# A change to a kernel

A Trainium2 kernel in raw Bass. Each change is traced through the code before it is run; then its result is given, and at the end why.

## The inputs

From the reference program:

~~~python
kernel_name = 'mk_seq_preln_d1_jaxref_r4_85e362'
_drawn_inputs = setup_inputs
def setup_inputs(seed: int=0):
    np.random.seed(seed)
    _w = jnp.asarray
    def _L0_attn_setup():
        import jax, jax.numpy as jnp
        import numpy as np
        B, S, D, H = (2, 512, 256, 16)
        HD = D // H
        key = jax.random.key(seed)
        ks = jax.random.split(key, 5)
        return {'x': jax.random.normal(ks[0], (B, S, D), dtype=jnp.float32), 'qkv_w': jax.random.normal(ks[1], (3 * D, D), dtype=jnp.float32) * (1.0 / np.sqrt(D)), 'qkv_b': jax.random.normal(ks[2], (3 * D,), dtype=jnp.float32) * 0.02, 'proj_w': jax.random.normal(ks[3], (D, D), dtype=jnp.float32) * (1.0 / np.sqrt(D)), 'proj_b': jax.random.normal(ks[4], (D,), dtype=jnp.float32) * 0.02}
    _L0_attn_in = _L0_attn_setup()
    def _L0_ffn_setup():
        import jax, jax.numpy as jnp
        import numpy as np
        FP8_MAX = 448.0
        key = jax.random.key(seed)
        k_x, k_w, k_b = jax.random.split(key, 3)
        B, S, IN, OUT = (4, 2048, 256, 256)
        x = jax.random.normal(k_x, (B, S, IN), dtype=jnp.float32)
        w_fp32 = jax.random.normal(k_w, (OUT, IN), dtype=jnp.float32)
        weight_fp8 = w_fp32.astype(jnp.float8_e4m3fn).astype(jnp.float32)
        bias = jax.random.normal(k_b, (OUT,), dtype=jnp.float32)
        input_scale = jnp.ones((1,), dtype=jnp.float32)
        weight_scale = jnp.ones((1,), dtype=jnp.float32)
        return {'x': x, 'weight_fp8': weight_fp8, 'bias': bias, 'input_scale': input_scale, 'weight_scale': weight_scale}
    _L0_ffn_in = _L0_ffn_setup()
    _d = {'L0_attn_x': _L0_attn_in['x'], 'L0_attn_qkv_w': _L0_attn_in['qkv_w'], 'L0_attn_qkv_b': _L0_attn_in['qkv_b'], 'L0_attn_proj_w': _L0_attn_in['proj_w'], 'L0_attn_proj_b': _L0_attn_in['proj_b'], 'L0_ffn_weight_fp8': _L0_ffn_in['weight_fp8'], 'L0_ffn_bias': _L0_ffn_in['bias'], 'L0_ffn_input_scale': _L0_ffn_in['input_scale'], 'L0_ffn_weight_scale': _L0_ffn_in['weight_scale']}
    _x0 = _d['L0_attn_x']
    _d['L0_attn_x'] = jax.random.normal(jax.random.fold_in(jax.random.key(seed), 1), (16, 512, 256), dtype=_x0.dtype)
    del _x0
    return _d
def setup_inputs(seed=0):
    import zlib
    import numpy as np
    out = dict(_drawn_inputs(seed))
    spreads = {}
    factors = {}
    for name, (base, spread) in spreads.items():
        noise = np.random.default_rng([zlib.crc32(name.encode()), seed]).standard_normal(out[name].shape)
        drawn = base * np.exp(spread * noise) if base else spread * noise
        out[name] = jnp.asarray(drawn.astype(out[name].dtype))
    for name, factor in factors.items():
        out[name] = (out[name] * factor).astype(out[name].dtype)
    return out
~~~

## The kernel

This version passes the check below. Parts that the changes do not touch are left out, as marked.

~~~python
from contextlib import ExitStack
import concourse.bass as bass
from concourse import mybir
F32 = mybir.dt.float32
BF16 = mybir.dt.bfloat16
U32 = mybir.dt.uint32
ALU = mybir.AluOpType
ACT = mybir.ActivationFunctionType
AX_X = mybir.AxisListType.X
P = 128
B, S, D, H = 16, 512, 256, 16
HD = D // H
SCALE = float(HD) ** -0.5
EPS = 1e-5
NJ = S // P
NC = D // P
HT = P // HD
NT = H // HT
Q_PARTS = [0, 0, 1, 0, 2, 1]
K_PARTS = [0, 1, 0, 2, 0, 1]
KR = HD * len(Q_PARTS)
KM = KR + 3
VW = 32
FP8_MAX = 448.0
FP8_MIN_NORMAL = 2.0 ** -6
FP8_ROUND = 1.5 * 2.0 ** 20
EXPONENT = 0x7F800000
STEPS = 32
UNITS = STEPS // 4
NSLOT = B + 3
LOOP_FROM, LOOP_TO = 4, 14
def block_kernel(nc, x, qkv_wT, qk_bT, v_bT, proj_wT, proj_b, lin_wT, lin_b, in_scale, w_scale, eye, out):
    x_d = x.rearrange("b (p j) d -> b p j d", j=NJ)
    out_d = out.rearrange("b (p j) d -> b p j d", j=NJ)
    with ExitStack() as ctx:
        def sb(name, shape, dt=F32):
            return ctx.enter_context(nc.sbuf_tensor(name, shape, dt))
        def ps(name, shape):
            return ctx.enter_context(nc.psum_tensor(name, shape, F32))
        def sem(name):
            return ctx.enter_context(nc.semaphore(name))
        wqkv = sb("wqkv", [P, NC, 3 * D])
        wproj = sb("wproj", [P, NC, D])
        wlin = sb("wlin", [P, NC, D])
        wlin_rest = sb("wlin_rest", [P, NC, D])
        wlin_p = sb("wlin_p", [P, 3, NC, D], BF16)
        b_qk = sb("b_qk", [P, 2 * NT])
        b_v = sb("b_v", [P, NT])
        b_v_rep = sb("b_v_rep", [P, NT, P])
        b_proj = sb("b_proj", [P, D])
        b_lin = sb("b_lin", [P, D])
        s_in = sb("s_in", [P, 1])
        s_w = sb("s_w", [P, 1])
        s_inv = sb("s_inv", [P, 1])
        ident = sb("ident", [P, P])
        ident_b = sb("ident_b", [P, P], BF16)
        half_neg = sb("half_neg", [P, NJ])
# ... lines 58 to 61 left out
        ve1 = sb("ve1", [P, NJ])
        rs1 = sb("rs1", [P, NJ])
        xn = sb("xn", [P, NJ, D])
        xnT = sb("xnT", [P, NC, S])
        parts = sb("parts", [P, 2 * NT, 3, S], BF16)
        whole = sb("whole", [P, 2, S])
        rest = sb("rest", [P, 2, S])
        qs = [sb(f"qs{i}", [P, H, S], BF16) for i in range(2)]
        ks = [sb(f"ks{i}", [P, H, S], BF16) for i in range(2)]
        vt = [sb(f"vt{i}", [P, NJ, H, VW]) for i in range(2)]
# ... lines 72 to 74 left out
        pt = [sb(f"pt{i}", [P, 4, 2, S]) for i in range(2)]
        ot = sb("ot", [P, S // 32, 32])
        rden = sb("rden", [P, S // 32])
        on = sb("on", [P, S // 32, 32])
        oT = sb("oT", [P, NT, S])
        xres = sb("xres", [P, NJ, D])
        h = sb("h", [P, NJ, D])
        hb = sb("hb", [P, NJ, D])
        st2 = sb("st2", [P, NJ, 6])
        mv2 = sb("mv2", [P, NJ, 2])
        nm2 = sb("nm2", [P, NJ])
        ve2 = sb("ve2", [P, NJ])
        rs2 = sb("rs2", [P, NJ])
        hn = sb("hn", [P, NJ, D])
        cr = sb("cr", [P, NJ, D])
        hq = sb("hq", [P, NJ, D], BF16)
        hqT = sb("hqT", [P, NC, S], BF16)
        y = sb("y", [P, NJ, D])
        ps_t = ps("ps_t", [P, 2, S])
        ps_s = ps("ps_s", [P, 2, 2, S])
        ps_o = ps("ps_o", [P, S])
        ps_m = ps("ps_m", [P, S])
        consts = sem("consts")
        const_v = sem("const_v")
        bias_done = sem("bias_done")
        ones = sem("ones")
        x_in = [sem(f"x_in{i}") for i in range(2)]
        xr_in = sem("xr_in")
        stacked = [[sem(f"stacked{t}{i}") for i in range(2)] for t in range(NT)]
        rows_in = [sem(f"rows_in{t}") for t in range(NT)]
        stored = sem("stored")
# ... lines 106 to 108 left out
        v_done = sem("v_done")
# ... lines 110 to 113 left out
        proj_done = sem("proj_done")
        xq_done = sem("xq_done")
        lin_done = sem("lin_done")
        xnT_ready = sem("xnT_ready")
        part1 = sem("part1")
        whole_ready = sem("whole_ready")
        v_ready = sem("v_ready")
        exp_done = sem("exp_done")
# ... lines 122 to 133 left out
        oT_ready = sem("oT_ready")
        h_ready = sem("h_ready")
# ... lines 136 to 138 left out
        y_ready = sem("y_ready")
        half_set = sem("half_set")
        rs1_ready = sem("rs1_ready")
        xn_ready = sem("xn_ready")
        rest_ready = sem("rest_ready")
        part2 = sem("part2")
        part3 = sem("part3")
        res_ready = sem("res_ready")
        rs2_pow = sem("rs2_pow")
        rs2_ready = sem("rs2_ready")
        hn_ready = sem("hn_ready")
        hb_ready = sem("hb_ready")
        sum_c = sem("sum_c")
        hq_ready = sem("hq_ready")
        def past(count):
            return not isinstance(count, int) or count > 0
        def run_slots(eng, slot):
            def present(u):
                return lambda behind: 0 <= u - behind < B
            for u in range(LOOP_FROM):
                slot(u, u % 2, present(u))
            with eng.Fori(0, (LOOP_TO - LOOP_FROM) // 2) as i:
                for half in range(2):
                    slot(i * 2 + (LOOP_FROM + half), half, lambda behind: True)
            for u in range(LOOP_TO, NSLOT):
                slot(u, u % 2, present(u))
        block = ctx.enter_context(nc.Block())
        @block.sync
        def _(sp):
            sp.dma_start(xin[0][:], x_d[0]).then_inc(x_in[0], 16)
            for dst, src in ((wqkv[:], qkv_wT.rearrange("(c p) e -> p c e", p=P)),
                             (ident[:], eye), (b_qk[:], qk_bT),
                             (b_v[:], v_bT),
                             (wproj[:], proj_wT.rearrange("(c p) e -> p c e", p=P)),
                             (wlin[:], lin_wT.rearrange("(c p) e -> p c e", p=P)),
                             (b_proj[:], proj_b.partition_broadcast(P)),
                             (b_lin[:], lin_b.partition_broadcast(P)),
                             (s_in[:], in_scale.partition_broadcast(P)),
                             (s_w[:], w_scale.partition_broadcast(P))):
                sp.dma_start(dst, src).then_inc(consts, 16)
            def settled():
                sp.sem_inc(met, 1)
# ... lines 181 to 184 left out
                sp.dma_start(xin[par][:], x_d[bass.ds(b, 1)].rearrange("a p j d -> (a p) j d")).then_inc(x_in[par], 16)
            def reload(b, par):
                if past(b):
                    sp.wait_ge(h_ready, 2 * b)
                settled()
                sp.dma_start(xres[:], x_d[bass.ds(b, 1)].rearrange("a p j d -> (a p) j d")).then_inc(xr_in, 16)
            def stack(b, par, t):
# ... lines 192 to 206 left out
            def store(b, par):
                sp.wait_ge(y_ready, 2 * b + 2)
                settled()
                sp.dma_start(out_d[bass.ds(b, 1)].rearrange("a p j d -> (a p) j d"), y[:]).then_inc(stored, 16)
            def slot(u, par, present):
                if present(-1):
                    load(u + 1, 1 - par)
                if present(2):
                    rows(u - 2, par, 1)
                    reload(u - 2, par)
                if present(0):
                    stack(u, par, 0)
                if present(1):
                    rows(u - 1, 1 - par, 0)
                if present(3):
                    store(u - 3, 1 - par)
                if present(0):
                    stack(u, par, 1)
# ... lines 225 to 227 left out
        def _(pe):
            bank_user = [None, 0, 0]
            def take_bank(u, name, n, behind):
                last, m, b = bank_user[0], bank_user[1], u - bank_user[2]
                if last in ("transpose_x", "project_qk", "project_v"):
                    reader, value = {"transpose_x": (xnT_ready, 2 * b), "project_qk": (whole_ready, 4 * b),
                                     "project_v": (v_ready, 2 * b)}[last]
                    pe.wait_ge(reader, value + m + 1)
                elif last == "transpose_max":
                    pe.wait_ge(nmax_split, 8 * b + 4 * m + 2)
                elif last == "project_out":
                    pe.wait_ge(h_ready, 2 * b + m + 1)
                elif last == "transpose_hq":
                    pe.wait_ge(hqT_ready, b + 1)
                elif last == "linear":
                    pe.wait_ge(y_ready, 2 * b + m + 1)
                bank_user[:] = [name, n, behind]
            def transpose_x(u, c):
                take_bank(u, "transpose_x", c, 0)
                pe.wait_ge(xn_ready, u + 1)
# ... lines 248 to 250 left out
            def project_qk(u, n):
                take_bank(u, "project_qk", n, 0)
                if n == 0:
                    pe.wait_ge(xnT_ready, 2 * u + 2)
                first = (n % 2) * D + (n // 2) * P
                for c in range(NC):
                    last = nc.tensor.matmul(ps_m[:], wqkv[:, c, first:first + P], xnT[:, c, :],
                                            start=(c == 0), stop=(c == NC - 1))
                last.then_inc(qk_done, 1)
            def project_v(u, half):
                take_bank(u, "project_v", half, 1)
                for j in range(2):
                    tok = slice((2 * half + j) * P, (2 * half + j + 1) * P)
                    for c in range(NC):
                        last = nc.tensor.matmul(ps_m[:, j * D:(j + 1) * D], xnT[:, c, tok], wqkv[:, c, 2 * D:3 * D],
                                                start=(c == 0), stop=(c == NC - 1))
                last.then_inc(v_done, 1)
            def transpose_max(u, t, behind):
                take_bank(u, "transpose_max", t, behind)
                pe.wait_ge(max_done, STEPS * (u - behind) + (t + 1) * STEPS // 2)
                nc.tensor.transpose(ps_m[0:HT * NJ, 0:P], mx[:, t, :], ident[:]).then_inc(mt_done, 1)
            def project_out(u, half):
                take_bank(u, "project_out", half, 3)
                if half == 0:
                    pe.wait_ge(oT_ready, NT * (u - 3) + NT)
                for j in range(2):
                    tok = slice((2 * half + j) * P, (2 * half + j + 1) * P)
                    for t in range(NT):
                        last = nc.tensor.matmul(ps_m[:, j * D:(j + 1) * D], oT[:, t, tok], wproj[:, t, :],
                                                start=(t == 0), stop=(t == NT - 1))
                last.then_inc(proj_done, 1)
            def transpose_hq(u):
                take_bank(u, "transpose_hq", 0, 3)
                pe.wait_ge(hq_ready, u - 3 + 1)
                psb = ps_m[:].bitcast(BF16)
                for c in range(NC):
                    for j in range(NJ):
                        last = nc.tensor.transpose(psb[:, c * S + j * P:c * S + (j + 1) * P],
                                                   hq[:, j, c * P:(c + 1) * P], ident_b[:])
                last.then_inc(xq_done, 1)
            def linear(u, half):
                take_bank(u, "linear", half, 3)
                if half == 0:
                    pe.wait_ge(hqT_ready, u - 3 + 1)
                for j in range(2):
# ... lines 296 to 302 left out
            def scores_t(b, par, s, a):
                n, i = s // 4, s % 4
                t, odd, kp = n // 4, n // 2 % 2, n % 2
                head = HT * t + 2 * i + odd
                if s in (0, STEPS // 2) and a == 0:
                    pe.wait_ge(rows_in[t], 48 * b + 48)
                if past(2 * STEPS * b + 2 * s + a - 1):
                    pe.wait_ge(exp_done, 2 * STEPS * b + 2 * s + a - 1)
                keys = slice((2 * kp + a) * P, (2 * kp + a + 1) * P)
                nc.tensor.matmul(ps_t[:, a, :], ks[par][0:KM, head, keys], qs[par][0:KM, head, :],
# ... lines 313 to 373 left out
                        scores_t(u - 2, par, s, 1)
                    if present(1):
                        scores(u - 1, 1 - par, s, 1)
            pe.wait_ge(consts, 160)
            pe.wait_ge(const_v, 7)
            for t in range(NT):
                last = nc.tensor.matmul(ps_m[:, 0:D], b_v_rep[:, t, :], wproj[:, t, :],
                                        start=(t == 0), stop=(t == NT - 1))
            last.then_inc(bias_done, 1)
            pe.wait_ge(const_v, 8)
            run_slots(pe, slot)
        @block.scalar
        def _(act):
            def exps(b, s, a):
                n, i = s // 4, s % 4
                if i == 0 and a == 0 and past(UNITS * b + n - 1):
                    act.wait_ge(pv_done, UNITS * b + n - 1)
                act.wait_ge(st_done, 2 * (STEPS * b + s) + a + 1)
                nc.scalar.activation(pt[n % 2][:, i, a, :], ps_t[:, a, :], ACT.Exp, scale=SCALE).then_inc(exp_done, 1)
            def copy_v(b, par, half):
                act.wait_ge(v_done, 2 * b + half + 1)
                if past(UNITS * (b - 1)):
                    act.wait_ge(pv_done, UNITS * (b - 1))
                nc.scalar.copy(vt[par][:, 2 * half:2 * half + 2, :, 0:HD],
                               ps_m[:].rearrange("p (j h e) -> p j h e", j=2, h=H)).then_inc(v_ready, 1)
            def copy_xnT(b, c):
                act.wait_ge(xt_done, 2 * b + c + 1)
                if past(b):
                    act.wait_ge(v_done, 2 * b)
                nc.scalar.copy(xnT[:, c, :], ps_m[:]).then_inc(xnT_ready, 1)
            def copy_qk(b, par, n):
                t, bias = n // 2, b_qk[:, (n % 2) * NT + n // 2:(n % 2) * NT + n // 2 + 1]
                act.wait_ge(qk_done, 4 * b + n + 1)
                if past(b):
                    act.wait_ge(stacked[t][1 - par], 96 * (b - 2 + par) + 192)
                nc.scalar.activation(parts[:, n, 0, :], ps_m[:], ACT.Identity, bias=bias).then_inc(part1, 1)
                if past(4 * b + n - 1):
                    act.wait_ge(rest_ready, 4 * b + n - 1)
                nc.scalar.activation(whole[:, n % 2, :], ps_m[:], ACT.Identity, bias=bias).then_inc(whole_ready, 1)
            def copy_hqT(b):
                act.wait_ge(xq_done, b + 1)
                if past(b):
                    act.wait_ge(lin_done, 2 * b)
                nc.scalar.copy(hqT[:].rearrange("p c n -> p (c n)"), ps_m[:].bitcast(BF16)).then_inc(hqT_ready, 1)
            def slot(u, par, present):
                for s in range(STEPS):
                    if present(2):
                        exps(u - 2, s, 0)
                    if s in (5, 7) and present(1):
                        copy_v(u - 1, 1 - par, s // 2 - 2)
                    if s in (13, 15) and present(0):
                        copy_xnT(u, s // 2 - 6)
                    if s in (17, 19) and present(0):
                        copy_qk(u, par, s // 2 - 8)
                    if s in (23, 25) and present(0):
                        copy_qk(u, par, s // 2 - 9)
                    if s == 27 and present(3):
                        copy_hqT(u - 3)
                    if present(2):
                        exps(u - 2, s, 1)
            act.wait_ge(consts, 160)
            run_slots(act, slot)
        @block.vector
        def _(dve):
            dve.memset(ks[0][96:KM, :, :], 1.0).then_inc(ones, 1)
            dve.memset(ks[1][96:KM, :, :], 1.0).then_inc(ones, 1)
            dve.memset(vt[0][:], 1.0).then_inc(ones, 1)
            dve.memset(vt[1][:], 1.0).then_inc(ones, 1)
            dve.memset(half_neg[:], -0.5).then_inc(half_set, 1)
            dve.wait_ge(ones, 4)
            dve.wait_ge(consts, 160)
            dve.tensor_copy(ident_b[:], ident[:]).then_inc(const_v, 1)
            dve.reciprocal(s_inv[:], s_in[:]).then_inc(const_v, 1)
            dve.tensor_scalar(wlin_rest[:], wlin[:], s_w[:, 0:1], None, ALU.mult).then_inc(const_v, 1)
            dve.wait_ge(const_v, 3)
            dve.tensor_copy(wlin_p[:, 0], wlin_rest[:]).then_inc(const_v, 1)
            dve.wait_ge(const_v, 4)
            dve.tensor_tensor(wlin[:], wlin_rest[:], wlin_p[:, 0], ALU.subtract).then_inc(const_v, 1)
            dve.wait_ge(const_v, 5)
            dve.tensor_copy(wlin_p[:, 1], wlin[:]).then_inc(ones, 1)
            dve.wait_ge(ones, 5)
            dve.tensor_tensor(wlin_p[:, 2], wlin[:], wlin_p[:, 1], ALU.subtract).then_inc(const_v, 1)
            dve.tensor_copy(b_v_rep[:], b_v[:].unsqueeze(2).to_broadcast([P, NT, P])).then_inc(const_v, 1)
            dve.wait_ge(bias_done, 1)
            dve.tensor_tensor(b_proj[:], ps_m[:, 0:D], b_proj[:], ALU.add).then_inc(const_v, 1)
            def maxima(b, s):
                t = s // (STEPS // 2)
                if s in (0, STEPS // 2) and past(NT * (b - 1) + t + 1):
# ... lines 462 to 522 left out
                                  ALU.mult).then_inc(on_ready, 1)
            def out_back(b, t):
                dve.wait_ge(on_ready, 4 * b + 2 * t + 2)
                if past(b):
                    dve.wait_ge(proj_done, 2 * b)
                dve.transpose(oT[:, t, :], on[:].rearrange("p a c -> p (a c)")).then_inc(oT_ready, 1)
            def add_residual(b, half):
                dve.wait_ge(proj_done, 2 * b + half + 1)
                if half == 0:
                    dve.wait_ge(res_ready, b + 1)
                    if past(b):
                        dve.wait_ge(hb_ready, b)
                tok = slice(2 * half, 2 * half + 2)
                dve.tensor_tensor(h[:, tok, :].rearrange("p j d -> p (j d)"), ps_m[:],
                                  xres[:, tok, :].rearrange("p j d -> p (j d)"), ALU.add).then_inc(h_ready, 1)
# ... lines 538 to 546 left out
            def finish_linear(b, half):
                dve.wait_ge(lin_done, 2 * b + half + 1)
                if half == 0:
                    dve.wait_ge(hb_ready, b + 1)
                    if past(b):
                        dve.wait_ge(stored, 16 * b)
                tok = slice(2 * half, 2 * half + 2)
                dve.scalar_tensor_tensor(out=y[:, tok, :].rearrange("p j d -> p (j d)"), in0=ps_m[:],
                                         scalar=s_in[:, 0:1], in1=hb[:, tok, :].rearrange("p j d -> p (j d)"),
                                         op0=ALU.mult, op1=ALU.add).then_inc(y_ready, 1)
            def slot(u, par, present):
                for s in range(STEPS):
# ... lines 559 to 595 left out
                            out_divide(u - 2, s // 8 - 1)
                        if s == 22:
                            out_back(u - 2, 0)
            run_slots(dve, slot)
        @block.gpsimd
        def _(pool):
            def settled():
                pool.sem_inc(met, 1)
# ... lines 604 to 611 left out
                    last = pool.tensor_scalar(xn[:, j, :], xin[par][:, j, :], nm1[:, j:j + 1], rs1[:, j:j + 1],
                                              ALU.add, ALU.mult)
                last.then_inc(xn_ready, 1)
            def add_bias(b):
                pool.wait_ge(xr_in, 16 * b + 16)
                pool.tensor_tensor(xres[:], xres[:], b_proj[:].unsqueeze(1).to_broadcast([P, NJ, D]),
                                   ALU.add).then_inc(res_ready, 1)
            def split(b, par, n):
                pool.wait_ge(whole_ready, 4 * b + n + 1)
                if past(4 * b + n - 1):
                    pool.wait_ge(part3, 4 * b + n - 1)
                pool.tensor_tensor(rest[:, n % 2, :], whole[:, n % 2, :], parts[:, n, 0, :],
                                   ALU.subtract).then_inc(rest_ready, 1)
                pool.wait_ge(rest_ready, 4 * b + n + 1)
                if past(b):
                    pool.wait_ge(stacked[n // 2][1 - par], 96 * (b - 2 + par) + 192)
                settled()
                pool.tensor_scalar(parts[:, n, 1, :], rest[:, n % 2, :], 1.0, 0.0, ALU.mult,
                                   ALU.add).then_inc(part2, 1)
                pool.wait_ge(part2, 4 * b + n + 1)
                pool.tensor_tensor(parts[:, n, 2, :], rest[:, n % 2, :], parts[:, n, 1, :],
                                   ALU.subtract).then_inc(part3, 1)
            def layernorm_h(b):
                pool.wait_ge(ln2_ready, 2 * b + 2)
                pool.tensor_tensor(rs2[:], ve2[:], half_neg[:], ALU.pow).then_inc(rs2_pow, 1)
                pool.wait_ge(rs2_pow, b + 1)
                settled()
                pool.tensor_scalar(rs2[:], rs2[:], s_inv[:, 0:1], 0.0, ALU.mult, ALU.add).then_inc(rs2_ready, 1)
                pool.wait_ge(rs2_ready, b + 1)
                settled()
                for j in range(NJ):
                    last = pool.tensor_scalar(hn[:, j, :], h[:, j, :], nm2[:, j:j + 1], rs2[:, j:j + 1],
                                              ALU.add, ALU.mult)
                last.then_inc(hn_ready, 1)
            def add_linear_bias(b):
                pool.wait_ge(h_ready, 2 * b + 2)
                if past(b):
                    pool.wait_ge(y_ready, 2 * b)
                pool.tensor_tensor(hb[:], h[:], b_lin[:].unsqueeze(1).to_broadcast([P, NJ, D]),
                                   ALU.add).then_inc(hb_ready, 1)
            def round_fp8(b):
                pool.wait_ge(round_c, b + 1)
                pool.tensor_tensor(hn[:], hn[:], cr[:], ALU.add).then_inc(sum_c, 1)
                pool.wait_ge(sum_c, b + 1)
                if past(b):
                    pool.wait_ge(xq_done, b)
                pool.tensor_tensor(hq[:], hn[:], cr[:], ALU.subtract).then_inc(hq_ready, 1)
            def slot(u, par, present):
                if present(0):
                    layernorm_x(u, par)
                if present(3):
                    add_bias(u - 3)
                    layernorm_h(u - 3)
                    add_linear_bias(u - 3)
                if present(0):
                    split(u, par, 0)
                if present(3):
                    round_fp8(u - 3)
                if present(0):
                    for n in range(1, 4):
                        split(u, par, n)
            pool.wait_ge(half_set, 1)
            pool.wait_ge(const_v, 8)
            run_slots(pool, slot)
def kernel(L0_attn_x, L0_attn_qkv_w, L0_attn_qkv_b, L0_attn_proj_w, L0_attn_proj_b,
           L0_ffn_weight_fp8, L0_ffn_bias, L0_ffn_input_scale, L0_ffn_weight_scale):
    import numpy as np
# ... lines 679 to 684 left out
        qk_bT=np.asarray(L0_attn_qkv_b)[order[:2 * D]].reshape(2 * NT, P).T,
        v_bT=np.asarray(L0_attn_qkv_b)[2 * D:].reshape(NT, P).T,
        proj_wT=np.asarray(L0_attn_proj_w).T, proj_b=L0_attn_proj_b,
        lin_wT=np.asarray(L0_ffn_weight_fp8).T, lin_b=L0_ffn_bias,
        in_scale=L0_ffn_input_scale, w_scale=L0_ffn_weight_scale,
        eye=np.eye(P, dtype=np.float32)).items()}
    nc = bacc.Bacc("TRN2", target_bir_lowering=False, num_devices=1)
    arrays = {f"in_{k}": np.ascontiguousarray(v) for k, v in a.items()}
    args = [nc.dram_tensor(k, v.shape, mybir.dt.from_np(v.dtype), kind="ExternalInput").ap()
            for k, v in arrays.items()]
    out = nc.dram_tensor("out_0", (B, S, D), F32, kind="ExternalOutput").ap()
# ... lines 696 to 699 left out
~~~

## The check

Each version is built for the chip and then run in the instruction-level simulator with its race detector on. The run must end, and the outputs must be finite and agree with the reference within bounds. A version can fail by a data race, a semaphore race, a deadlock, NaN or inf, wrong values, a read of memory that it has not written, or a refusal by the build. The simulator fills memory that was never written with NaN and refuses most reads of bytes that still belong to an earlier tile.

## Change 1, to the kernel above

~~~diff
--- before.py
+++ after.py
@@ -3,6 +3,7 @@
 from concourse import mybir
 F32 = mybir.dt.float32
 BF16 = mybir.dt.bfloat16
+F32R = mybir.dt.float32r
 U32 = mybir.dt.uint32
 ALU = mybir.AluOpType
 ACT = mybir.ActivationFunctionType
@@ -18,6 +19,7 @@
 NT = H // HT
 Q_PARTS = [0, 0, 1, 0, 2, 1]
 K_PARTS = [0, 1, 0, 2, 0, 1]
+PAIRS = [(0, 0), (0, 1), (1, 0)]
 KR = HD * len(Q_PARTS)
 KM = KR + 3
 VW = 32
@@ -39,14 +41,11 @@
             return ctx.enter_context(nc.psum_tensor(name, shape, F32))
         def sem(name):
             return ctx.enter_context(nc.semaphore(name))
-        wqkv = sb("wqkv", [P, NC, 3 * D])
-        wproj = sb("wproj", [P, NC, D])
-        wlin = sb("wlin", [P, NC, D])
-        wlin_rest = sb("wlin_rest", [P, NC, D])
+        wqkv_p = sb("wqkv_p", [P, 2, NC, 3 * D], F32R)
+        wproj_p = sb("wproj_p", [P, 2, NC, D], F32R)
         wlin_p = sb("wlin_p", [P, 3, NC, D], BF16)
         b_qk = sb("b_qk", [P, 2 * NT])
         b_v = sb("b_v", [P, NT])
-        b_v_rep = sb("b_v_rep", [P, NT, P])
         b_proj = sb("b_proj", [P, D])
         b_lin = sb("b_lin", [P, D])
         s_in = sb("s_in", [P, 1])
@@ -62,10 +61,10 @@
         ve1 = sb("ve1", [P, NJ])
         rs1 = sb("rs1", [P, NJ])
         xn = sb("xn", [P, NJ, D])
-        xnT = sb("xnT", [P, NC, S])
+        xnT = sb("xnT", [P, S])
+        xnT_p = sb("xnT_p", [P, 2, NC, S], F32R)
         parts = sb("parts", [P, 2 * NT, 3, S], BF16)
         whole = sb("whole", [P, 2, S])
-        rest = sb("rest", [P, 2, S])
         qs = [sb(f"qs{i}", [P, H, S], BF16) for i in range(2)]
         ks = [sb(f"ks{i}", [P, H, S], BF16) for i in range(2)]
         vt = [sb(f"vt{i}", [P, NJ, H, VW]) for i in range(2)]
@@ -76,28 +75,36 @@
         ot = sb("ot", [P, S // 32, 32])
         rden = sb("rden", [P, S // 32])
         on = sb("on", [P, S // 32, 32])
-        oT = sb("oT", [P, NT, S])
+        oT = sb("oT", [P, S])
+        oT_p = sb("oT_p", [P, 2, NT, S], F32R)
         xres = sb("xres", [P, NJ, D])
         h = sb("h", [P, NJ, D])
-        hb = sb("hb", [P, NJ, D])
         st2 = sb("st2", [P, NJ, 6])
         mv2 = sb("mv2", [P, NJ, 2])
         nm2 = sb("nm2", [P, NJ])
         ve2 = sb("ve2", [P, NJ])
         rs2 = sb("rs2", [P, NJ])
         hn = sb("hn", [P, NJ, D])
-        cr = sb("cr", [P, NJ, D])
+        cr = xres
         hq = sb("hq", [P, NJ, D], BF16)
         hqT = sb("hqT", [P, NC, S], BF16)
-        y = sb("y", [P, NJ, D])
+        room = pt[0][:].rearrange("p i a n -> p (i a n)")
+        wqkv = room[:, 0:NC * 3 * D].rearrange("p (c e) -> p c e", c=NC)
+        wproj = room[:, NC * 3 * D:NC * 4 * D].rearrange("p (c e) -> p c e", c=NC)
+        wlin = room[:, NC * 4 * D:NC * 5 * D].rearrange("p (c e) -> p c e", c=NC)
+        wlin_rest = room[:, NC * 5 * D:NC * 6 * D].rearrange("p (c e) -> p c e", c=NC)
+        b_v_rep = room[:, NC * 6 * D:NC * 6 * D + NT * P].rearrange("p (t m) -> p t m", t=NT)
         ps_t = ps("ps_t", [P, 2, S])
         ps_s = ps("ps_s", [P, 2, 2, S])
         ps_o = ps("ps_o", [P, S])
         ps_m = ps("ps_m", [P, S])
+        w_in = sem("w_in")
         consts = sem("consts")
+        wqkv_ready = sem("wqkv_ready")
         const_v = sem("const_v")
         bias_done = sem("bias_done")
         ones = sem("ones")
+        ks_ones = sem("ks_ones")
         x_in = [sem(f"x_in{i}") for i in range(2)]
         xr_in = sem("xr_in")
         stacked = [[sem(f"stacked{t}{i}") for i in range(2)] for t in range(NT)]
@@ -115,6 +122,8 @@
         xq_done = sem("xq_done")
         lin_done = sem("lin_done")
         xnT_ready = sem("xnT_ready")
+        xnT_high = sem("xnT_high")
+        oT_high = sem("oT_high")
         part1 = sem("part1")
         whole_ready = sem("whole_ready")
         v_ready = sem("v_ready")
@@ -142,6 +151,8 @@
         xn_ready = sem("xn_ready")
         rest_ready = sem("rest_ready")
         part2 = sem("part2")
+        xnT_low = sem("xnT_low")
+        oT_low = sem("oT_low")
         part3 = sem("part3")
         res_ready = sem("res_ready")
         rs2_pow = sem("rs2_pow")
@@ -152,11 +163,13 @@
         hq_ready = sem("hq_ready")
         def past(count):
             return not isinstance(count, int) or count > 0
-        def run_slots(eng, slot):
+        def run_slots(eng, slot, prepare=None):
             def present(u):
                 return lambda behind: 0 <= u - behind < B
             for u in range(LOOP_FROM):
                 slot(u, u % 2, present(u))
+                if u == 0 and prepare:
+                    prepare()
             with eng.Fori(0, (LOOP_TO - LOOP_FROM) // 2) as i:
                 for half in range(2):
                     slot(i * 2 + (LOOP_FROM + half), half, lambda behind: True)
@@ -166,11 +179,10 @@
         @block.sync
         def _(sp):
             sp.dma_start(xin[0][:], x_d[0]).then_inc(x_in[0], 16)
-            for dst, src in ((wqkv[:], qkv_wT.rearrange("(c p) e -> p c e", p=P)),
-                             (ident[:], eye), (b_qk[:], qk_bT),
-                             (b_v[:], v_bT),
-                             (wproj[:], proj_wT.rearrange("(c p) e -> p c e", p=P)),
-                             (wlin[:], lin_wT.rearrange("(c p) e -> p c e", p=P)),
+            for dst, src in ((ident[:], eye), (wqkv, qkv_wT.rearrange("(c p) e -> p c e", p=P)), (b_qk[:], qk_bT)):
+                sp.dma_start(dst, src).then_inc(w_in, 16)
+            for dst, src in ((wproj, proj_wT.rearrange("(c p) e -> p c e", p=P)), (b_v[:], v_bT),
+                             (wlin, lin_wT.rearrange("(c p) e -> p c e", p=P)),
                              (b_proj[:], proj_b.partition_broadcast(P)),
                              (b_lin[:], lin_b.partition_broadcast(P)),
                              (s_in[:], in_scale.partition_broadcast(P)),
@@ -185,7 +197,7 @@
                 sp.dma_start(xin[par][:], x_d[bass.ds(b, 1)].rearrange("a p j d -> (a p) j d")).then_inc(x_in[par], 16)
             def reload(b, par):
                 if past(b):
-                    sp.wait_ge(h_ready, 2 * b)
+                    sp.wait_ge(hq_ready, b)
                 settled()
                 sp.dma_start(xres[:], x_d[bass.ds(b, 1)].rearrange("a p j d -> (a p) j d")).then_inc(xr_in, 16)
             def stack(b, par, t):
@@ -207,7 +219,7 @@
             def store(b, par):
                 sp.wait_ge(y_ready, 2 * b + 2)
                 settled()
-                sp.dma_start(out_d[bass.ds(b, 1)].rearrange("a p j d -> (a p) j d"), y[:]).then_inc(stored, 16)
+                sp.dma_start(out_d[bass.ds(b, 1)].rearrange("a p j d -> (a p) j d"), h[:]).then_inc(stored, 16)
             def slot(u, par, present):
                 if present(-1):
                     load(u + 1, 1 - par)
@@ -241,6 +253,8 @@
                     pe.wait_ge(hqT_ready, b + 1)
                 elif last == "linear":
                     pe.wait_ge(y_ready, 2 * b + m + 1)
+                elif last == "bias":
+                    pe.wait_ge(const_v, 4)
                 bank_user[:] = [name, n, behind]
             def transpose_x(u, c):
                 take_bank(u, "transpose_x", c, 0)
@@ -251,19 +265,24 @@
             def project_qk(u, n):
                 take_bank(u, "project_qk", n, 0)
                 if n == 0:
-                    pe.wait_ge(xnT_ready, 2 * u + 2)
+                    pe.wait_ge(xnT_low, 2 * u + 2)
+                    if isinstance(u, int) and u == 0:
+                        pe.wait_ge(wqkv_ready, 2)
                 first = (n % 2) * D + (n // 2) * P
-                for c in range(NC):
-                    last = nc.tensor.matmul(ps_m[:], wqkv[:, c, first:first + P], xnT[:, c, :],
-                                            start=(c == 0), stop=(c == NC - 1))
+                for m, (pw, px) in enumerate(PAIRS):
+                    for c in range(NC):
+                        last = nc.tensor.matmul(ps_m[:], wqkv_p[:, pw, c, first:first + P], xnT_p[:, px, c, :],
+                                                start=(m == 0 and c == 0), stop=(m == 2 and c == NC - 1))
                 last.then_inc(qk_done, 1)
             def project_v(u, half):
                 take_bank(u, "project_v", half, 1)
                 for j in range(2):
                     tok = slice((2 * half + j) * P, (2 * half + j + 1) * P)
-                    for c in range(NC):
-                        last = nc.tensor.matmul(ps_m[:, j * D:(j + 1) * D], xnT[:, c, tok], wqkv[:, c, 2 * D:3 * D],
-                                                start=(c == 0), stop=(c == NC - 1))
+                    for m, (pw, px) in enumerate(PAIRS):
+                        for c in range(NC):
+                            last = nc.tensor.matmul(ps_m[:, j * D:(j + 1) * D], xnT_p[:, px, c, tok],
+                                                    wqkv_p[:, pw, c, 2 * D:3 * D],
+                                                    start=(m == 0 and c == 0), stop=(m == 2 and c == NC - 1))
                 last.then_inc(v_done, 1)
             def transpose_max(u, t, behind):
                 take_bank(u, "transpose_max", t, behind)
@@ -271,16 +290,22 @@
                 nc.tensor.transpose(ps_m[0:HT * NJ, 0:P], mx[:, t, :], ident[:]).then_inc(mt_done, 1)
             def project_out(u, half):
                 take_bank(u, "project_out", half, 3)
+                if isinstance(u, int) and u == 3:
+                    pe.wait_ge(const_v, 9)
                 if half == 0:
-                    pe.wait_ge(oT_ready, NT * (u - 3) + NT)
+                    pe.wait_ge(oT_low, NT * (u - 3) + NT)
                 for j in range(2):
                     tok = slice((2 * half + j) * P, (2 * half + j + 1) * P)
-                    for t in range(NT):
-                        last = nc.tensor.matmul(ps_m[:, j * D:(j + 1) * D], oT[:, t, tok], wproj[:, t, :],
-                                                start=(t == 0), stop=(t == NT - 1))
+                    for m, (pw, px) in enumerate(PAIRS):
+                        for t in range(NT):
+                            last = nc.tensor.matmul(ps_m[:, j * D:(j + 1) * D], oT_p[:, px, t, tok],
+                                                    wproj_p[:, pw, t, :],
+                                                    start=(m == 0 and t == 0), stop=(m == 2 and t == NT - 1))
                 last.then_inc(proj_done, 1)
             def transpose_hq(u):
                 take_bank(u, "transpose_hq", 0, 3)
+                if isinstance(u, int) and u == 3:
+                    pe.wait_ge(const_v, 9)
                 pe.wait_ge(hq_ready, u - 3 + 1)
                 psb = ps_m[:].bitcast(BF16)
                 for c in range(NC):
@@ -289,6 +314,8 @@
                                                    hq[:, j, c * P:(c + 1) * P], ident_b[:])
                 last.then_inc(xq_done, 1)
             def linear(u, half):
+                if isinstance(u, int) and u == 3:
+                    pe.wait_ge(const_v, 9)
                 take_bank(u, "linear", half, 3)
                 if half == 0:
                     pe.wait_ge(hqT_ready, u - 3 + 1)
@@ -306,6 +333,8 @@
                 head = HT * t + 2 * i + odd
                 if s in (0, STEPS // 2) and a == 0:
                     pe.wait_ge(rows_in[t], 48 * b + 48)
+                    if isinstance(b, int) and b == 0:
+                        pe.wait_ge(ks_ones, 2)
                 if past(2 * STEPS * b + 2 * s + a - 1):
                     pe.wait_ge(exp_done, 2 * STEPS * b + 2 * s + a - 1)
                 keys = slice((2 * kp + a) * P, (2 * kp + a + 1) * P)
@@ -374,24 +403,30 @@
                         scores_t(u - 2, par, s, 1)
                     if present(1):
                         scores(u - 1, 1 - par, s, 1)
-            pe.wait_ge(consts, 160)
-            pe.wait_ge(const_v, 7)
-            for t in range(NT):
-                last = nc.tensor.matmul(ps_m[:, 0:D], b_v_rep[:, t, :], wproj[:, t, :],
-                                        start=(t == 0), stop=(t == NT - 1))
-            last.then_inc(bias_done, 1)
-            pe.wait_ge(const_v, 8)
-            run_slots(pe, slot)
+            def prepare():
+                pe.wait_ge(consts, 16 * 7)
+                pe.wait_ge(const_v, 2)
+                take_bank(0, "bias", 0, 0)
+                for t in range(NT):
+                    last = nc.tensor.matmul(ps_m[:, 0:D], b_v_rep[:, t, :], wproj[:, t, :],
+                                            start=(t == 0), stop=(t == NT - 1))
+                last.then_inc(bias_done, 1)
+            pe.wait_ge(w_in, 48)
+            run_slots(pe, slot, prepare)
         @block.scalar
         def _(act):
             def exps(b, s, a):
                 n, i = s // 4, s % 4
                 if i == 0 and a == 0 and past(UNITS * b + n - 1):
                     act.wait_ge(pv_done, UNITS * b + n - 1)
+                if isinstance(b, int) and b == 0 and s == 0:
+                    act.wait_ge(const_v, 9)
                 act.wait_ge(st_done, 2 * (STEPS * b + s) + a + 1)
                 nc.scalar.activation(pt[n % 2][:, i, a, :], ps_t[:, a, :], ACT.Exp, scale=SCALE).then_inc(exp_done, 1)
             def copy_v(b, par, half):
                 act.wait_ge(v_done, 2 * b + half + 1)
+                if isinstance(b, int) and b == 0:
+                    act.wait_ge(ones, 2)
                 if past(UNITS * (b - 1)):
                     act.wait_ge(pv_done, UNITS * (b - 1))
                 nc.scalar.copy(vt[par][:, 2 * half:2 * half + 2, :, 0:HD],
@@ -400,7 +435,15 @@
                 act.wait_ge(xt_done, 2 * b + c + 1)
                 if past(b):
                     act.wait_ge(v_done, 2 * b)
-                nc.scalar.copy(xnT[:, c, :], ps_m[:]).then_inc(xnT_ready, 1)
+                nc.scalar.copy(xnT_p[:, 0, c, :], ps_m[:]).then_inc(xnT_high, 1)
+                if past(2 * b + c):
+                    act.wait_ge(xnT_low, 2 * b + c)
+                nc.scalar.copy(xnT[:], ps_m[:]).then_inc(xnT_ready, 1)
+            def copy_oT(b, t):
+                act.wait_ge(oT_ready, NT * b + t + 1)
+                if past(b):
+                    act.wait_ge(proj_done, 2 * b)
+                nc.scalar.copy(oT_p[:, 0, t, :], oT[:]).then_inc(oT_high, 1)
             def copy_qk(b, par, n):
                 t, bias = n // 2, b_qk[:, (n % 2) * NT + n // 2:(n % 2) * NT + n // 2 + 1]
                 act.wait_ge(qk_done, 4 * b + n + 1)
@@ -408,7 +451,7 @@
                     act.wait_ge(stacked[t][1 - par], 96 * (b - 2 + par) + 192)
                 nc.scalar.activation(parts[:, n, 0, :], ps_m[:], ACT.Identity, bias=bias).then_inc(part1, 1)
                 if past(4 * b + n - 1):
-                    act.wait_ge(rest_ready, 4 * b + n - 1)
+                    act.wait_ge(part3, 4 * b + n - 1)
                 nc.scalar.activation(whole[:, n % 2, :], ps_m[:], ACT.Identity, bias=bias).then_inc(whole_ready, 1)
             def copy_hqT(b):
                 act.wait_ge(xq_done, b + 1)
@@ -419,6 +462,10 @@
                 for s in range(STEPS):
                     if present(2):
                         exps(u - 2, s, 0)
+                    if s == 6 and present(3):
+                        copy_oT(u - 3, 1)
+                    if s == 24 and present(2):
+                        copy_oT(u - 2, 0)
                     if s in (5, 7) and present(1):
                         copy_v(u - 1, 1 - par, s // 2 - 2)
                     if s in (13, 15) and present(0):
@@ -431,31 +478,37 @@
                         copy_hqT(u - 3)
                     if present(2):
                         exps(u - 2, s, 1)
-            act.wait_ge(consts, 160)
+            act.wait_ge(w_in, 48)
             run_slots(act, slot)
         @block.vector
         def _(dve):
-            dve.memset(ks[0][96:KM, :, :], 1.0).then_inc(ones, 1)
-            dve.memset(ks[1][96:KM, :, :], 1.0).then_inc(ones, 1)
-            dve.memset(vt[0][:], 1.0).then_inc(ones, 1)
-            dve.memset(vt[1][:], 1.0).then_inc(ones, 1)
-            dve.memset(half_neg[:], -0.5).then_inc(half_set, 1)
-            dve.wait_ge(ones, 4)
-            dve.wait_ge(consts, 160)
-            dve.tensor_copy(ident_b[:], ident[:]).then_inc(const_v, 1)
-            dve.reciprocal(s_inv[:], s_in[:]).then_inc(const_v, 1)
-            dve.tensor_scalar(wlin_rest[:], wlin[:], s_w[:, 0:1], None, ALU.mult).then_inc(const_v, 1)
-            dve.wait_ge(const_v, 3)
-            dve.tensor_copy(wlin_p[:, 0], wlin_rest[:]).then_inc(const_v, 1)
-            dve.wait_ge(const_v, 4)
-            dve.tensor_tensor(wlin[:], wlin_rest[:], wlin_p[:, 0], ALU.subtract).then_inc(const_v, 1)
-            dve.wait_ge(const_v, 5)
-            dve.tensor_copy(wlin_p[:, 1], wlin[:]).then_inc(ones, 1)
-            dve.wait_ge(ones, 5)
-            dve.tensor_tensor(wlin_p[:, 2], wlin[:], wlin_p[:, 1], ALU.subtract).then_inc(const_v, 1)
-            dve.tensor_copy(b_v_rep[:], b_v[:].unsqueeze(2).to_broadcast([P, NT, P])).then_inc(const_v, 1)
-            dve.wait_ge(bias_done, 1)
-            dve.tensor_tensor(b_proj[:], ps_m[:, 0:D], b_proj[:], ALU.add).then_inc(const_v, 1)
+            def prepare():
+                dve.memset(half_neg[:], -0.5).then_inc(half_set, 1)
+                dve.wait_ge(w_in, 48)
+                dve.tensor_copy(wqkv_p[:, 0], wqkv).then_inc(wqkv_ready, 1)
+                dve.wait_ge(wqkv_ready, 1)
+                dve.tensor_tensor(wqkv_p[:, 1], wqkv, wqkv_p[:, 0].bitcast(F32), ALU.subtract).then_inc(wqkv_ready, 1)
+            def prepare_more():
+                dve.wait_ge(consts, 16 * 7)
+                dve.reciprocal(s_inv[:], s_in[:]).then_inc(const_v, 1)
+                dve.tensor_copy(b_v_rep, b_v[:].unsqueeze(2).to_broadcast([P, NT, P])).then_inc(const_v, 1)
+                dve.memset(vt[0][:], 1.0).then_inc(ones, 1)
+                dve.memset(vt[1][:], 1.0).then_inc(ones, 1)
+                dve.tensor_copy(wproj_p[:, 0], wproj).then_inc(const_v, 1)
+                dve.wait_ge(bias_done, 1)
+                dve.tensor_tensor(b_proj[:], ps_m[:, 0:D], b_proj[:], ALU.add).then_inc(const_v, 1)
+                dve.wait_ge(const_v, 3)
+                dve.tensor_tensor(wproj_p[:, 1], wproj, wproj_p[:, 0].bitcast(F32), ALU.subtract).then_inc(const_v, 1)
+                dve.tensor_copy(ident_b[:], ident[:]).then_inc(const_v, 1)
+                dve.tensor_scalar(wlin_rest, wlin, s_w[:, 0:1], None, ALU.mult).then_inc(const_v, 1)
+                dve.wait_ge(const_v, 7)
+                dve.tensor_copy(wlin_p[:, 0], wlin_rest).then_inc(const_v, 1)
+                dve.wait_ge(const_v, 8)
+                dve.tensor_tensor(wlin, wlin_rest, wlin_p[:, 0], ALU.subtract).then_inc(ones, 1)
+                dve.wait_ge(ones, 3)
+                dve.tensor_copy(wlin_p[:, 1], wlin).then_inc(ones, 1)
+                dve.wait_ge(ones, 4)
+                dve.tensor_tensor(wlin_p[:, 2], wlin, wlin_p[:, 1], ALU.subtract).then_inc(const_v, 1)
             def maxima(b, s):
                 t = s // (STEPS // 2)
                 if s in (0, STEPS // 2) and past(NT * (b - 1) + t + 1):
@@ -523,15 +576,15 @@
                                   ALU.mult).then_inc(on_ready, 1)
             def out_back(b, t):
                 dve.wait_ge(on_ready, 4 * b + 2 * t + 2)
-                if past(b):
-                    dve.wait_ge(proj_done, 2 * b)
-                dve.transpose(oT[:, t, :], on[:].rearrange("p a c -> p (a c)")).then_inc(oT_ready, 1)
+                if past(NT * b + t):
+                    dve.wait_ge(oT_low, NT * b + t)
+                dve.transpose(oT[:], on[:].rearrange("p a c -> p (a c)")).then_inc(oT_ready, 1)
             def add_residual(b, half):
                 dve.wait_ge(proj_done, 2 * b + half + 1)
                 if half == 0:
                     dve.wait_ge(res_ready, b + 1)
                     if past(b):
-                        dve.wait_ge(hb_ready, b)
+                        dve.wait_ge(stored, 16 * b)
                 tok = slice(2 * half, 2 * half + 2)
                 dve.tensor_tensor(h[:, tok, :].rearrange("p j d -> p (j d)"), ps_m[:],
                                   xres[:, tok, :].rearrange("p j d -> p (j d)"), ALU.add).then_inc(h_ready, 1)
@@ -548,11 +601,9 @@
                 dve.wait_ge(lin_done, 2 * b + half + 1)
                 if half == 0:
                     dve.wait_ge(hb_ready, b + 1)
-                    if past(b):
-                        dve.wait_ge(stored, 16 * b)
                 tok = slice(2 * half, 2 * half + 2)
-                dve.scalar_tensor_tensor(out=y[:, tok, :].rearrange("p j d -> p (j d)"), in0=ps_m[:],
-                                         scalar=s_in[:, 0:1], in1=hb[:, tok, :].rearrange("p j d -> p (j d)"),
+                dve.scalar_tensor_tensor(out=h[:, tok, :].rearrange("p j d -> p (j d)"), in0=ps_m[:],
+                                         scalar=s_in[:, 0:1], in1=h[:, tok, :].rearrange("p j d -> p (j d)"),
                                          op0=ALU.mult, op1=ALU.add).then_inc(y_ready, 1)
             def slot(u, par, present):
                 for s in range(STEPS):
@@ -596,7 +647,8 @@
                             out_divide(u - 2, s // 8 - 1)
                         if s == 22:
                             out_back(u - 2, 0)
-            run_slots(dve, slot)
+            prepare()
+            run_slots(dve, slot, prepare_more)
         @block.gpsimd
         def _(pool):
             def settled():
@@ -612,24 +664,36 @@
                     last = pool.tensor_scalar(xn[:, j, :], xin[par][:, j, :], nm1[:, j:j + 1], rs1[:, j:j + 1],
                                               ALU.add, ALU.mult)
                 last.then_inc(xn_ready, 1)
+            def low_xnT(b, c):
+                pool.wait_ge(xnT_ready, 2 * b + c + 1)
+                if past(b):
+                    pool.wait_ge(v_done, 2 * b)
+                pool.tensor_tensor(xnT_p[:, 1, c, :], xnT[:], xnT_p[:, 0, c, :].bitcast(F32),
+                                   ALU.subtract).then_inc(xnT_low, 1)
+            def low_oT(b, t):
+                pool.wait_ge(oT_high, NT * b + t + 1)
+                if past(b):
+                    pool.wait_ge(proj_done, 2 * b)
+                pool.tensor_tensor(oT_p[:, 1, t, :], oT[:], oT_p[:, 0, t, :].bitcast(F32),
+                                   ALU.subtract).then_inc(oT_low, 1)
             def add_bias(b):
                 pool.wait_ge(xr_in, 16 * b + 16)
+                if isinstance(b, int) and b == 0:
+                    pool.wait_ge(const_v, 9)
                 pool.tensor_tensor(xres[:], xres[:], b_proj[:].unsqueeze(1).to_broadcast([P, NJ, D]),
                                    ALU.add).then_inc(res_ready, 1)
             def split(b, par, n):
                 pool.wait_ge(whole_ready, 4 * b + n + 1)
-                if past(4 * b + n - 1):
-                    pool.wait_ge(part3, 4 * b + n - 1)
-                pool.tensor_tensor(rest[:, n % 2, :], whole[:, n % 2, :], parts[:, n, 0, :],
+                pool.tensor_tensor(whole[:, n % 2, :], whole[:, n % 2, :], parts[:, n, 0, :],
                                    ALU.subtract).then_inc(rest_ready, 1)
                 pool.wait_ge(rest_ready, 4 * b + n + 1)
                 if past(b):
                     pool.wait_ge(stacked[n // 2][1 - par], 96 * (b - 2 + par) + 192)
                 settled()
-                pool.tensor_scalar(parts[:, n, 1, :], rest[:, n % 2, :], 1.0, 0.0, ALU.mult,
+                pool.tensor_scalar(parts[:, n, 1, :], whole[:, n % 2, :], 1.0, 0.0, ALU.mult,
                                    ALU.add).then_inc(part2, 1)
                 pool.wait_ge(part2, 4 * b + n + 1)
-                pool.tensor_tensor(parts[:, n, 2, :], rest[:, n % 2, :], parts[:, n, 1, :],
+                pool.tensor_tensor(parts[:, n, 2, :], whole[:, n % 2, :], parts[:, n, 1, :],
                                    ALU.subtract).then_inc(part3, 1)
             def layernorm_h(b):
                 pool.wait_ge(ln2_ready, 2 * b + 2)
@@ -644,10 +708,8 @@
                                               ALU.add, ALU.mult)
                 last.then_inc(hn_ready, 1)
             def add_linear_bias(b):
-                pool.wait_ge(h_ready, 2 * b + 2)
-                if past(b):
-                    pool.wait_ge(y_ready, 2 * b)
-                pool.tensor_tensor(hb[:], h[:], b_lin[:].unsqueeze(1).to_broadcast([P, NJ, D]),
+                pool.wait_ge(hn_ready, b + 1)
+                pool.tensor_tensor(h[:], h[:], b_lin[:].unsqueeze(1).to_broadcast([P, NJ, D]),
                                    ALU.add).then_inc(hb_ready, 1)
             def round_fp8(b):
                 pool.wait_ge(round_c, b + 1)
@@ -660,19 +722,33 @@
                 if present(0):
                     layernorm_x(u, par)
                 if present(3):
+                    low_oT(u - 3, 1)
                     add_bias(u - 3)
                     layernorm_h(u - 3)
+                if present(0):
+                    low_xnT(u, 0)
+                    low_xnT(u, 1)
+                if present(3):
                     add_linear_bias(u - 3)
                 if present(0):
                     split(u, par, 0)
                 if present(3):
                     round_fp8(u - 3)
                 if present(0):
-                    for n in range(1, 4):
-                        split(u, par, n)
+                    split(u, par, 1)
+                if present(2):
+                    low_oT(u - 2, 0)
+                if present(0):
+                    split(u, par, 2)
+                    split(u, par, 3)
+            def prepare():
+                pool.wait_ge(part3, 4)
+                pool.memset(ks[0][KR:KM, :, :], 1.0).then_inc(ks_ones, 1)
+                pool.wait_ge(ks_ones, 1)
+                pool.memset(ks[1][KR:KM, :, :], 1.0).then_inc(ks_ones, 1)
+                pool.wait_ge(ks_ones, 2)
             pool.wait_ge(half_set, 1)
-            pool.wait_ge(const_v, 8)
-            run_slots(pool, slot)
+            run_slots(pool, slot, prepare)
 def kernel(L0_attn_x, L0_attn_qkv_w, L0_attn_qkv_b, L0_attn_proj_w, L0_attn_proj_b,
            L0_ffn_weight_fp8, L0_ffn_bias, L0_ffn_input_scale, L0_ffn_weight_scale):
     import numpy as np
~~~

### Trace

1. The hunks in order.
 - Constants: F32R and PAIRS are added.
 - Buffers: wqkv, wproj, wlin, wlin_rest and b_v_rep become views of pt[0] (`room`). New are wqkv_p, wproj_p, xnT_p and oT_p in F32R. xnT and oT shrink to one chunk. rest, hb and y go, and cr becomes xres.
 - Semaphores: w_in, wqkv_ready, ks_ones, xnT_high, oT_high, xnT_low and oT_low are added.
 - run_slots takes a prepare hook after slot 0.
 - SP: input DMAs split over w_in and consts. reload waits on hq_ready. store reads h.
 - PE: "bias" bank user, three-pair matmuls, const_v 9 gates, a ks_ones gate, and bias in prepare.
 - ACT: const_v and ones gates, two xnT copies, copy_oT, and copy_qk on part3.
 - DVE: prepare and prepare_more; out_back, add_residual and finish_linear.
 - Pool: low_xnT, low_oT, in-place split and bias, new order, ks memset.

2. Space. Freed per partition: wqkv 6, wproj 2, wlin 2, wlin_rest 2, b_v_rep 1, xnT 2, oT 2, rest 4, hb 4, cr 4, y 4 = 33 KiB. Added: wqkv_p 12, wproj_p 4, xnT_p 8, oT_p 8 = 32 KiB. The total falls. The views end at 1536, 2048, 2560, 3072 and 3328 floats, and `pt[0]` holds 4*2*512 = 4096. They are disjoint and inside.

3. DMA counts. w_in carries ident, wqkv and b_qk = 48, and PE, ACT and DVE wait for 48. consts carries wproj, b_v, wlin, b_proj, b_lin, s_in and s_w = 7, and the waits are `16 * 7`. Only full totals are waited on, so completion order among these DMAs does not matter.

4. const_v count: s_inv 1, b_v_rep 2, wproj_p[0] 3, b_proj 4, wproj_p[1] 5, ident_b 6, wlin_rest 7, wlin_p[0] 8, wlin_p[2] 9. DVE is the only incrementer, and its queue is strict FIFO per the Trainium skill's "PSUM — Partial Sum Buffer". `wait_ge(const_v, 3)` covers wproj_p[0], 7 covers wlin_rest, 8 covers wlin_p[0]. ones: vt0 1, vt1 2, wlin 3, wlin_p[1] 4. `wait_ge(ones, 3)` and 4 match.

5. Can exps overwrite weights in pt[0] early? The first write is exps(0, 0, 0) in slot 2, behind `act.wait_ge(const_v, 9)`. The ninth increment is the last DVE operation reading the area, and it follows the wqkv_p operations on the same engine. PE's read of wproj ended before bias_done, which DVE waited on. All readers are finished.

6. Bias and its bank. After slot 0, take_bank sees project_qk, n=3, and waits whole_ready 4. ACT gives that in slot 0; its copy_qk(3) needs part3 2, from pool's split 0 and 1. PE then waits const_v 2, from the start of prepare_more, which does not wait on PE beforehand. DVE waits bias_done, reads ps_m, and raises const_v to 4. The next bank user waits 4. There is no cycle, and no second user is in the bank during the read.

7. First uses of the moved constants. project_qk at u=0 waits wqkv_ready 2. PE's transpose_hq and linear at u=3 wait const_v 9. Pool's add_bias(0) waits 9, which also covers s_inv and b_lin for its later operations. copy_v(0) in slot 1 waits ones 2, which covers vt[1] for b=1. half_neg keeps half_set.

8. ks rows 96..98: `pool.memset(ks[0][KR:KM, :, :], 1.0)` covers the same rows as the old memset at 96. scores_t(0) waits ks_ones 2, so ks[1] for b=1 is covered too. The body of scores, left out, is not judged. Pool's wait for part3 4 is met by its own slot 0.

9. xnT chain. b=0: ACT writes xnT_p[0,0], then xnT, then xnT_ready 1. Pool waits 1, subtracts, xnT_low 1. c=1 waits xnT_low 1 before rewriting xnT, giving xnT_low 2. project_qk waits 2. For b=7: the writes wait v_done 14, the end of project_v(6), and xnT needs xnT_low 14. b=15 needs 30 for v_done and 30 for xnT_low. Pool waits only on xnT_ready while reading xnT_p[0], but that write is the preceding ACT operation on a FIFO queue.

10. oT chain. out_back(b,t) waits oT_low 2b+t. copy_oT waits oT_ready 2b+t+1 and proj_done 2b; low_oT waits oT_high 2b+t+1; project_out waits oT_low 2b+2. For b=0: out_back(0,1) waits oT_low 1, raised by pool in slot 2 between split 1 and split 2. For b=15: 30 and 31, with low_oT(15,1) in slot 18. Each buffer has a wait for both directions.

11. Can ACT's new stops lock? At s=24 in slot u it needs DVE's out_back(u-2,0) at DVE s=22. PE steps up to 22 need exps no later than that, through `2 * s + a - 1`. Those are already issued. At s=6 it needs out_back(u-3,1), whose position is left out. PE at s=6 needs exp_done through s=5, which ACT has supplied.

12. Can pool's order lock? low_oT(u-3,1) follows layernorm_x(u), and low_xnT(u) follows layernorm_h(u-3). So project_out depends on ln1 of u, and project_qk on ln2 of u-3. The positions of ln1_finish and ln2_finish in the DVE slot are left out. Nothing printed sets them after the PE steps that would then be stopped. low_oT(u-2,0) precedes split 2, while ACT's s=25 copy_qk(3) needs only part3 4b+2, from split 1. That part closes; the DVE positions stay open.

13. whole in place. copy_qk n reuses whole[n%2] last used by n-2, and waits part3 4b+n-1, exactly the split of n-2. At b=1, n=0 that is 3, the split of n=2. Splits wait rest_ready and part2 on themselves before rereading.

14. cr = xres. rounding_constant(b) writes after DVE's own add_residual(b) reads, given that it needs hn. round_fp8(b) reads, raising hq_ready to b+1. reload(b+1) waits hq_ready b+1. In slot u, SP stops at reload(u-2) until round_fp8(u-3). Does that need anything SP issues later? It needs split(u,0), add_residual(u-3) with stored 16(u-3), and the rows at u-2. store(u-4) and stack(u-1) were issued in slot u-1, and rows(u-2, 1) precedes reload. No cycle: in slot 3, reload(1) waits hq_ready 1 from round_fp8(0).

15. h in place. Pool's add_linear_bias waits hn_ready b+1, after ln2_ready, so pool's read of h is over; the bodies of ln2 on DVE are left out, but layernorm_h waits `2 * b + 2` on them. finish_linear waits hb_ready. store waits y_ready 2b+2, and add_residual(b+1) waits stored 16(b+1). The lost hb_ready wait is implied by that store.

16. Numerics and legality. PAIRS gives high*high, high*low and low*high; the dropped term is low*low. Both operands of each such matmul are F32R. start is set once per region, and region j=0 is complete before j=1 clears the bank's bits, so the bits rule in the PSUM page is respected. Pool touches only SBUF. The Trainium skill does not say how F32R outputs round; the bitcast to F32 reads back the bytes actually stored, so the low part follows the stored high part.

17. No printed line fails. The riskiest new access is the weights inside pt[0] against the first exponentials, closed by `act.wait_ge(const_v, 9)`. The remaining risk is a hang through pool's new order against DVE positions not printed, then an F32R build refusal. The forecast is that the version passes.

Verdict before the run: it passes the check (chance of passing: 79 in 100).

### Result

The version passed the check.

## Why change 1 passed

A near version failed with a data race:

~~~text
RaceCondition: Serialization hazard (Pool instruction with Q7 core 6 writing SBUF partitions 96-111 then Pool instruction with Q7 core 0 writing SBUF partitions 96-111): the earlier instruction is Pool instruction #24 and engine Pool is only synchronized with Pool instructions through #23 when the current instruction issues; two Q7 cores both reading, or both writing, the same 16 SBUF partitions at the same time can corrupt data and hang the Pool engine (seen on trn2 hardware). Make the Pool engine wait for the earlier instruction's completion before it issues the current one.
Earlier instruction:
[cut]
~~~

From that version to this one:

~~~diff
--- before.py
+++ after.py
@@ -743,6 +743,9 @@
                     split(u, par, 3)
             def prepare():
+                pool.wait_ge(part3, 4)
                 pool.memset(ks[0][KR:KM, :, :], 1.0).then_inc(ks_ones, 1)
+                pool.wait_ge(ks_ones, 1)
                 pool.memset(ks[1][KR:KM, :, :], 1.0).then_inc(ks_ones, 1)
+                pool.wait_ge(ks_ones, 2)
             pool.wait_ge(half_set, 1)
             run_slots(pool, slot, prepare)
~~~

`KR` is 16 * 6 = 96, so `pool.memset(ks[0][KR:KM, :, :], 1.0)` starts at partition 96 and covers three partitions. A Pool instruction's Q7 cores are counted from its operand's start partition, so core 0 serves 96-111 there. In the full-height `split` operations just before, starting at partition 0, core 6 serves 96-111. Program order does not hold core 0 back until core 6 has finished.

`pool.wait_ge(part3, 4)` keeps this right: `split` raises `part3` once, four times in slot 0, so the wait covers the last subtract.

The near version lacks the three waits. Its message names core 6 writing 96-111, then core 0 writing 96-111. That is likely the last write of `parts[:, n, 2, :]` against the first memset; the message cuts off the instruction text.

`pool.wait_ge(ks_ones, 2)` likely guards the reverse change, memset core 0 before the next full-height operation's core 6 (not run alone). Both memsets use core 0, so this message does not show a need for `pool.wait_ge(ks_ones, 1)`.

The deciding rule comes from the message and the settled core mapping. The Trainium skill's "GPSIMD Engine Reference" separately says that consecutive Pool instructions are not a barrier between cores.

On a chip. No chip run of this version is shown, and a pass in the simulator leaves that open.

The trace in hindsight. The forecast was right. No step closed the Q7 hazard. Step 8 checked rows and counts and treated `part3` 4 only as a wait that can be met.

Step 6 is false: "PE then waits const_v 2" follows the bank wait there, but the code puts `pe.wait_ge(const_v, 2)` before `take_bank(0, "bias", 0, 0)`. Step 9 is false: "Pool waits only on xnT_ready"; for b above 0, `low_xnT` also waits `v_done` at 2 * b.

Steps 11, 12, 14 and 15 rested partly on left-out DVE or PE placements and bodies. The pass settles, for the simulator, the doubts about a hang from Pool's order and an F32R refusal.

To carry over. When a Pool memset on a partition slice starting above 0 is moved between full-height Pool operations, recompute which Q7 core serves each 16 partitions from each operand's start, and look for a completion wait on both sides.
